# A change to a kernel

A Trainium2 kernel in raw Bass. Each change is traced through the code before it is run; then its result is given, and at the end why.

## The inputs

From the reference program:

~~~python
kernel_name = 'mk_early_fusion_d1_tok_img512_r4_073b1d'
~~~

The reference program's inputs, by name, type and shape:

~~~text
x: float32 [16, 3, 176, 208]
txt: float32 [16, 128, 128]
L0_tok_W: float32 [128, 768]
L0_tok_b: float32 [128]
L0_tok_cls_token: float32 [1, 1, 128]
L0_tok_pos_emb: float32 [1, 144, 1]
L0_attn_in_w: float32 [512, 128]
L0_attn_in_b: float32 [512]
L0_attn_conv_w: float32 [256, 1, 4]
L0_attn_conv_b: float32 [256]
L0_attn_xp_w: float32 [288, 256]
L0_attn_xp_b: float32 [288]
L0_attn_dt_w: float32 [256, 256]
L0_attn_dt_b: float32 [256]
L0_attn_A_log: float32 [256, 16]
L0_attn_D_skip: float32 [256]
L0_attn_out_w: float32 [128, 256]
L0_attn_out_b: float32 [128]
L0_attn_ln_g: float32 [128]
L0_attn_ln_b: float32 [128]
L0_ffn_Wr: float32 [128, 8]
L0_ffn_W1: float32 [8, 128, 512]
L0_ffn_b1: float32 [8, 512]
L0_ffn_W2: float32 [8, 512, 128]
L0_ffn_b2: float32 [8, 128]
~~~

## The kernel

This version passes the check below. Parts that the changes do not touch are left out, as marked.

~~~python
from contextlib import ExitStack
import concourse.bass as bass
from concourse import mybir
ALU = mybir.AluOpType
ACT = mybir.ActivationFunctionType
AX = mybir.AxisListType
F32 = mybir.dt.float32
BF16 = mybir.dt.bfloat16
I32 = mybir.dt.int32
P = 128
B = 16
NPATCH = 143
TI = NPATCH + 1
T = TI + 128
KT = 6
NH = 2
NS = 16
KC = 4
E = 8
FT = 4
CAP = 1024
CHUNK = 512
LOG_FLOOR = -13.815510557964274
LOG_EPS_HALF = 9.210340371976184
SERIES_BELOW = 1.0 / 128
NBITS = 30
S_GONE = -104.0
RANGES = [(0, 16, 16), (16, 48, 8), (64, T - 64, 2)]
V_INB, V_CB, V_DTIN, V_DTB, V_D, V_OUTB, V_LNG, V_LNB, V_EPS, V_LE, V_B1 = 0, 4, 6, 8, 10, 12, 13, 14, 15, 16, 17
V_B2 = V_B1 + E * FT
NV = V_B2 + E
def each_batch(eng, body):
    body(0, 0, True)
    body(1, 1, True)
# ... lines 35 to 50 left out
def nothing(*_):
    pass
def build_program(nc, patches, txt, tokw, tok_rows, tok_cols, vecs, inw, convw, xpw, xpb, dtw, alog, outw, wr,
                  w1, w2, ident_c, sel_c, group_c, below_c, mean_c, bits_i, bits_f, out):
    h_save = nc.dram_tensor("h_save", [P, B, T], F32, kind="Internal").ap()
    with ExitStack() as ctx:
        def sb(name, shape, dt=F32):
            return ctx.enter_context(nc.sbuf_tensor(name, shape, dt))
        def sem(name):
            return ctx.enter_context(nc.semaphore(name))
        bank = [ctx.enter_context(nc.psum_tensor(f"bank{i}", [P, 512], F32)) for i in range(8)]
        WORK = 10952
        work = sb("work", [P, WORK])
        xn = sb("xn", [P, B, T])
# ... lines 65 to 67 left out
        bc = sb("bc", [96, B, T], BF16)
        vec = sb("vec", [P, NV])
        hvec = sb("hvec", [P, NV])
        ident = sb("ident", [P, P])
        sel = sb("sel", [96, 32, P], BF16)
# ... lines 73 to 82 left out
        def view(arr, off, *shape, rows=P, dtype=F32):
            size = 1
            for d in shape:
                size *= d
            v = arr[0:rows, off:off + (size if dtype != BF16 else size // 2)]
            if dtype != F32:
                v = v.bitcast(dtype)
            names = "abcd"[:len(shape)]
            return v if len(shape) == 1 else v.rearrange(
                f"p ({' '.join(names)}) -> p {' '.join(names)}", **dict(zip(names, shape)))
# ... lines 93 to 97 left out
            def take(self, *shape, **kw):
                size = 1
                for d in shape:
                    size *= d
                v = view(work, self.off, *shape, **kw)
                self.off += size if kw.get("dtype") != BF16 else size // 2
                assert self.off <= WORK, self.off
                return v
# ... lines 106 to 111 left out
        stage_done = [sem(f"stage{k}_done") for k in range(9)]
        def fence(eng, k):
            eng.drain().then_inc(stage_done[k], 1)
            eng.wait_ge(stage_done[k], 4)
        passed = sem("passed")
        def apart(eng):
            eng.sem_inc(passed, 1)
# ... lines 119 to 127 left out
        EARLY = [(vec[:, :], vecs), (tokw_s, tokw), (tokr_s, tok_rows), (tokc_s, tok_cols), (meanm[:, :], mean_c)]
        LATE = [(ident[:, :], ident_c), (inw_s[:, :], inw), (convw_s[:, :], convw), (xpw_s[:, :, :], xpw),
# ... lines 130 to 226 left out
        SETUP = NH * (KC + 1) + 2
# ... lines 228 to 380 left out
        TILE = max(NH * g * (1 + tl) for _, tl, g in RANGES)
# ... lines 382 to 389 left out
        S = {n: sem(f"scan_{n}") for n in ("bmm", "cmm", "ccopy", "clip", "logsum", "logtail", "decay", "gate", "src",
                                           "inp", "state", "tail", "out", "added")}
        OF = {"pe": ("bmm", "cmm"), "act": ("ccopy", "decay", "gate"), "pool": ("out", "added"),
# ... lines 393 to 396 left out
        LAST = len(RANGES) - 1
# ... lines 398 to 415 left out
            def body(self, buf):
                return self.seg(buf)[:, :, 1:]
# ... lines 418 to 478 left out
            def head(x):
                until(act, "clip", x.k)
                until(act, "state", x.k - 2)
                nc.scalar.activation(x.body(s_a[x.s]), x.body(s_u), ACT.Exp).then_inc(S["decay"], 1)
                until(act, "logtail" if x.carries else "logsum", x.k)
                nc.scalar.activation(x.flat(s_L[x.s]), x.flat(s_L[x.s]), ACT.Tanh, scale=0.5,
                                     bias=vec[:, V_LE:V_LE + 1]).then_inc(S["gate"], 1)
                until(act, "cmm", x.k)
                until(act, "out", x.k - 2)
                nc.scalar.copy(s_c[x.s][:, 0:x.gb * x.tl], bank[2 + x.s][:, 0:x.gb * x.tl]).then_inc(S["ccopy"], 1)
# ... lines 489 to 516 left out
            def head(x):
                until(dve, "decay", x.k - 1)
                until(dve, "logsum", x.k - 1)
                if x.carried:
                    nc.vector.tensor_scalar(x.seg(s_u)[:, :, 0:1], x.carry(carryL).rearrange(
                        "p (s o) -> p s o", o=1), 1.0, None, ALU.mult).then_inc(s_pads, 1)
                for h in range(NH):
                    a = nc.vector.tensor_scalar(x.body_bh(s_u)[:, :, h, :], x.array(dt)[:, :, h, :],
                                                negA[:, h, bass.ds(x.n, 1)], LOG_FLOOR, ALU.mult, ALU.max)
                a.then_inc(S["clip"], 1)
                until(dve, "clip", x.k)
                until(dve, "inp", x.k - 2)
                nc.vector.tensor_tensor_scan(x.flat(s_L[x.s]), x.flat(s_mask), x.flat(s_u), 0.0, ALU.mult,
                                             ALU.add).then_inc(S["logsum"], 1)
                if x.carries:
                    until(dve, "logsum", x.k)
                    nc.vector.tensor_scalar(x.carry(carryL), x.seg(s_L[x.s])[:, :, x.tl:].rearrange(
                        "p s o -> p (s o)"), 1.0, None, ALU.mult).then_inc(S["logtail"], 1)
# ... lines 535 to 567 left out
                nc.gpsimd.tensor_tensor(x.array(xs), x.array(xs), x.body_bh(s_w[x.s]), ALU.add).then_inc(S["added"], 1)
# ... lines 569 to 629 left out
        bigx = xs[:, :, :, :].rearrange("p b h t -> p (b h t)")
        bigd = dt[:, :, :, :].rearrange("p b h t -> p (b h t)")
        bigy = dtx[:, :, :, :].rearrange("p b h t -> p (b h t)")
        lg_mm, lg_ev, lg_moved, rt_in, rt_pe, rt_dve, rt_act, rt_cand, wt_moved, w_in = (
            sem(n) for n in ("lg_mm", "lg_ev", "lg_moved", "rt_in", "rt_pe", "rt_dve", "rt_act", "rt_cand", "wt_moved",
                             "w_in"))
        lg = view(bigy, 0, B, T, rows=E)
        wrow = view(bigy, 0, B * T, rows=32)
        wq = view(bigy, B * T, B * T, rows=32, dtype=BF16)
        wsp = bc[:, :, :].rearrange("p b t -> p (b t)")
        lgr = view(bigx, 0, T)
        prob, flag, pick, ones_t = (view(bigx, T * i, T) for i in (1, 2, 3, 4))
        group, below = view(bigx, T * 5, P), view(bigx, T * 5 + P, P)
        bitI, bitF = view(bigx, T * 5 + 2 * P, NBITS, dtype=I32), view(bigx, T * 5 + 2 * P + 32, NBITS)
        sm = view(bigx, T * 5 + 2 * P + 64, 32)
        smi = sm.bitcast(I32)
        rowv = view(bigx, T * 5 + 2 * P + 96, P, rows=1)
        rowe = view(bigx, T * 5 + 3 * P + 96, E, rows=1)
        rowx = view(bigx, T * 5 + 3 * P + 96 + E, P, rows=1)
        C_MAX, C_NEG, C_SUM, C_INV, C_THR, C_CNT, C_ADD, C_CAND, C_GT, C_EQ, C_PRI, C_NEED = range(12)
        def col(c):
            return sm[:, c:c + 1]
        def coli(c):
            return smi[:, c:c + 1]
# ... lines 654 to 664 left out
        def route_sync(sp):
            sp.wait_ge(lg_ev, B)
            for e in range(E):
                sp.dma_start(lgr[e * B:(e + 1) * B, :], lg[e:e + 1, :, :]).then_inc(lg_moved, 16)
            sp.wait_ge(rt_dve, R_WEIGHTS)
            for e in range(E):
                sp.dma_start(wrow[NS + e:NS + e + 1, :].rearrange("e (b t) -> e b t", b=B),
                             pick[e * B:(e + 1) * B, :]).then_inc(wt_moved, 16)
        R_BITS = 8
        R_WEIGHTS = R_BITS + 3 * NBITS + 11
        def route_pe(pe):
            n = [0]
            def mm(out_, lhsT, rhs, ve, ac=0):
                pe.wait_ge(rt_dve, ve)
                if ac:
                    pe.wait_ge(rt_act, ac)
                n[0] += 1
                nc.tensor.matmul(out_, lhsT, rhs, start=True, stop=True).then_inc(rt_pe, 1)
            pe.wait_ge(rt_in, 16 * 4)
            pe.wait_ge(rt_dve, 2)
            nc.tensor.transpose(bank[4][0:1, 0:P], col(C_MAX), ident[:, :]).then_inc(rt_pe, 1)
            mm(bank[5][:, 0:1], rowx[:, :], ident[0:1, 0:1], 4)
            mm(bank[6][:, 0:1], group, col(C_SUM), 5, 1)
            with pe.Fori(0, NBITS) as i:
                pe.wait_ge(rt_dve, i * 3 + (R_BITS + 1))
                nc.tensor.matmul(bank[7][:, 0:1], group, col(C_CNT), start=True, stop=True).then_inc(rt_pe, 1)
            base = R_BITS + 3 * NBITS
            mm(bank[4][:, 0:1], group, col(C_GT), base + 2)
            mm(bank[5][:, 0:1], below, col(C_EQ), base + 4)
        def route_act(act):
            act.wait_ge(rt_dve, 5)
            nc.scalar.activation(prob, lgr, ACT.Exp, bias=col(C_NEG), accum_out=col(C_SUM)).then_inc(rt_act, 1)
        def route_dve(dve):
            n = [0]
            def did(ins):
                n[0] += 1
                ins.then_inc(rt_dve, 1)
                dve.wait_ge(rt_dve, n[0])
            dve.wait_ge(rt_in, 16 * 4)
            did(nc.vector.memset(ones_t, 1.0))
            dve.wait_ge(lg_moved, 16 * E)
            did(nc.vector.tensor_reduce(col(C_MAX), lgr, AX.X, ALU.max))
            dve.wait_ge(rt_pe, 1)
            did(nc.vector.tensor_reduce(rowe, bank[4][0:1, 0:P].rearrange("p (e b) -> p e b", e=E), AX.X,
                                        ALU.max))
            did(nc.vector.tensor_copy(rowx.rearrange("p (e b) -> p e b", e=E),
                                      rowe.rearrange("p (e o) -> p e o", o=1).to_broadcast([1, E, B])))
            dve.wait_ge(rt_pe, 2)
            did(nc.vector.tensor_scalar(col(C_NEG), bank[5][:, 0:1], -1.0, None, ALU.mult))
            dve.wait_ge(rt_pe, 3)
            did(nc.vector.reciprocal(col(C_INV), bank[6][:, 0:1]))
            did(nc.vector.tensor_scalar(prob, prob, col(C_INV), None, ALU.mult))
            did(nc.vector.memset(coli(C_THR), 0))
            assert n[0] == R_BITS
            with dve.Fori(0, NBITS) as i:
                nc.vector.tensor_tensor(coli(C_CAND), coli(C_THR), bitI[:, bass.ds(i, 1)],
                                        ALU.bitwise_or).then_inc(rt_cand, 1)
                dve.wait_ge(rt_cand, i + 1)
                nc.vector.tensor_scalar(flag, prob, col(C_CAND), None, ALU.is_ge, ALU.add,
                                        accum_out=col(C_CNT)).then_inc(rt_dve, 1)
                dve.wait_ge(rt_pe, i + 4)
                nc.vector.tensor_scalar(coli(C_ADD), bank[7][:, 0:1], float(CAP), bitF[:, bass.ds(i, 1)], ALU.is_ge,
                                        ALU.mult).then_inc(rt_dve, 1)
                dve.wait_ge(rt_dve, i * 3 + (R_BITS + 2))
                nc.vector.tensor_tensor(coli(C_THR), coli(C_THR), coli(C_ADD), ALU.bitwise_or).then_inc(rt_dve, 1)
                dve.wait_ge(rt_dve, i * 3 + (R_BITS + 3))
            n[0] += 3 * NBITS
            did(nc.vector.tensor_scalar(flag, prob, col(C_THR), None, ALU.is_gt))
            did(nc.vector.tensor_reduce(col(C_GT), flag, AX.X, ALU.add))
            did(nc.vector.tensor_scalar(lgr, prob, col(C_THR), None, ALU.is_equal))
            did(nc.vector.tensor_reduce(col(C_EQ), lgr, AX.X, ALU.add))
            did(nc.vector.tensor_tensor_scan(pick, ones_t, lgr, 0.0, ALU.mult, ALU.add))
            dve.wait_ge(rt_pe, 3 + NBITS + 2)
            did(nc.vector.tensor_scalar(pick, pick, bank[5][:, 0:1], bank[4][:, 0:1], ALU.add, ALU.add))
            did(nc.vector.tensor_scalar(pick, pick, float(CAP), None, ALU.is_le))
            did(nc.vector.tensor_tensor(pick, pick, lgr, ALU.mult))
            did(nc.vector.tensor_tensor(pick, pick, flag, ALU.add))
            did(nc.vector.tensor_tensor(pick, pick, prob, ALU.mult))
            did(nc.vector.memset(wrow, 0.0))
            assert n[0] == R_WEIGHTS
            dve.wait_ge(wt_moved, 16 * E)
            did(nc.vector.tensor_copy(wsp[0:32, :], wrow))
            did(nc.vector.tensor_tensor(wrow, wrow, wsp[0:32, :], ALU.subtract))
            did(nc.vector.tensor_copy(wq, wrow))
            did(nc.vector.tensor_copy(wsp[32:64, :], wq))
            did(nc.vector.tensor_tensor(wsp[64:96, :], wrow, wq, ALU.subtract))
        hid = [view(bigx, 2600 + i * FT * CHUNK, FT, CHUNK) for i in range(2)]
        w1_s = view(bigd, 0, E, FT * P)
        w2_s = view(bigd, E * FT * P, E, FT * P)
        part = [view(bigx, 2600 + 2 * FT * CHUNK + s * CHUNK, CHUNK) for s in range(2)]
        M = {n: sem(f"moe_{n}") for n in ("hid", "gelu", "out", "wmm", "oev", "scaled", "added")}
        stored = sem("stored")
        hflat = work[:, 0:B * T]
        xflat = xn[:, :, :].rearrange("p b t -> p (b t)")
        def experts(eng, before, head, tail, after):
            def chunk(c, n):
                before(c, n)
                head(c, n, 0, 0)
                for e in range(E):
                    if e + 1 < E:
                        head(c, n, e + 1, (e + 1) % 2)
                    tail(c, n, e, e % 2)
                after(c, n)
            with eng.Fori(0, B * T // CHUNK) as c:
                chunk(c, CHUNK)
            chunk(B * T // CHUNK, B * T % CHUNK)
        def tokens(arr, c, n):
            return arr[:, bass.ds(c * CHUNK, n)]
        def moe_pe(pe):
            pe.wait_ge(w_in, 32)
            def hidden(c, n, e, s):
                k = c * E + e
                for f in range(FT):
                    pe.wait_ge(M["gelu"], k * FT + (f + 1))
                    nc.tensor.matmul(bank[f][:, 0:n], w1_s[:, bass.ds(e, 1), f * P:(f + 1) * P].rearrange(
                        "p o m -> p (o m)"), tokens(xflat, c, n), start=True, stop=True).then_inc(M["hid"], 1)
            def outputs(c, n, e, s):
                k = c * E + e
                pe.wait_ge(M["scaled"], k + 1)
                nc.tensor.matmul(bank[6 + s][:, 0:n], sel[:, bass.ds(e + NS, 1), :].rearrange("p o m -> p (o m)"),
                                 tokens(wsp, c, n), start=True, stop=True).then_inc(M["wmm"], 1)
                pe.wait_ge(M["oev"], k + 1)
                for f in range(FT):
                    pe.wait_ge(M["gelu"], k * FT + (f + 1 + FT))
                    mm = nc.tensor.matmul(bank[4 + s][:, 0:n], w2_s[:, bass.ds(e, 1), f * P:(f + 1) * P].rearrange(
                        "p o m -> p (o m)"), hid[s][:, f, 0:n], start=(f == 0), stop=(f == FT - 1))
                mm.then_inc(M["out"], 1)
            pe.sem_inc(M["out"], 2)
            experts(pe, nothing, hidden, outputs, nothing)
        def moe_act(act):
            act.sem_inc(M["gelu"], FT)
            act.sem_inc(M["oev"], 2)
            def gelu(c, n, e, s):
                k = c * E + e
                act.wait_ge(M["out"], k + 1)
                for f in range(FT):
                    act.wait_ge(M["hid"], k * FT + (f + 1))
                    nc.scalar.activation(hid[s][:, f, 0:n], bank[f][:, 0:n], ACT.Gelu,
                                         bias=vec[:, bass.ds(e * FT + (V_B1 + f), 1)]).then_inc(M["gelu"], 1)
            def evict(c, n, e, s):
                k = c * E + e
                act.wait_ge(M["out"], k + 3)
                act.wait_ge(M["added"], k + 1)
                nc.scalar.activation(part[s][:, 0:n], bank[4 + s][:, 0:n], ACT.Identity,
                                     bias=vec[:, bass.ds(e + V_B2, 1)]).then_inc(M["oev"], 1)
            experts(act, nothing, gelu, evict, nothing)
        def moe_dve(dve):
            dve.sem_inc(M["scaled"], 2)
            dve.sem_inc(M["added"], 2)
            def add(c, n, e, s):
                k = c * E + e
                dve.wait_ge(M["oev"], k + 3)
                dve.wait_ge(M["wmm"], k + 1)
                nc.vector.tensor_tensor(part[s][:, 0:n], part[s][:, 0:n], bank[6 + s][:, 0:n],
                                        ALU.mult).then_inc(M["scaled"], 1)
                dve.wait_ge(M["scaled"], k + 3)
                dve.wait_ge(M["added"], k + 2)
                nc.vector.tensor_tensor(tokens(hflat, c, n), tokens(hflat, c, n), part[s][:, 0:n],
                                        ALU.add).then_inc(M["added"], 1)
            experts(dve, nothing, nothing, add, nothing)
        def moe_sync(sp):
            def store(c, n):
                sp.wait_ge(M["added"], c * E + (E + 2))
                sp.dma_start(out[:, bass.ds(c * CHUNK, n)], tokens(hflat, c, n)).then_inc(stored, 16)
            with sp.Fori(0, B * T // CHUNK) as c:
                store(c, CHUNK)
            store(B * T // CHUNK, B * T % CHUNK)
            sp.wait_ge(stored, 16 * (B * T // CHUNK + 1))
        @block.sync
        def _(sp):
            tok_sync(sp)
            sp.wait_ge(stage_done[1], 4)
            sp.dma_start(h_save, hT).then_inc(h_saved, 16)
            sp.wait_ge(stage_done[4], 4)
            sp.dma_start(hT, h_save).then_inc(h_back, 16)
            sp.wait_ge(stage_done[7], 4)
            for dst, src in ((group, group_c), (below, below_c), (bitI, bits_i), (bitF, bits_f)):
                sp.dma_start(dst, src).then_inc(rt_in, 16)
            sp.dma_start(w1_s, w1).then_inc(w_in, 16)
            sp.dma_start(w2_s, w2).then_inc(w_in, 16)
            route_sync(sp)
            moe_sync(sp)
        @block.tensor
        def _(pe):
            for k, stage in enumerate((tok_pe, ln_in.pe, conv_pe, steps_pe, scan_pe, gate_pe, ln_blk.pe, ln_moe.pe)):
                stage(pe)
                fence(pe, k)
            logits_pe(pe)
            route_pe(pe)
            fence(pe, 8)
            moe_pe(pe)
        @block.scalar
        def _(act):
            for k, stage in enumerate((tok_act, ln_in.act, conv_act, steps_act, scan_act, gate_act, ln_blk.act,
                                       ln_moe.act)):
                stage(act)
                fence(act, k)
            logits_act(act)
            route_act(act)
            fence(act, 8)
            moe_act(act)
        @block.vector
        def _(dve):
            for k, stage in enumerate((nothing, ln_in.dve, lambda e: (conv_setup_dve(e), conv_dve(e)), steps_dve,
                                       scan_dve, gate_dve, block_dve, ln_moe.dve)):
                stage(dve)
                fence(dve, k)
            route_dve(dve)
            fence(dve, 8)
            moe_dve(dve)
        @block.gpsimd
        def _(pool):
            for k, stage in enumerate((tok_pool, nothing, nothing, steps_pool, lambda e: (e.wait_ge(h_saved, 16), scan_pool(e)),
                                       nothing, nothing, nothing, nothing)):
                stage(pool)
                fence(pool, k)
def kernel(x, txt, L0_tok_W, L0_tok_b, L0_tok_cls_token, L0_tok_pos_emb, L0_attn_in_w, L0_attn_in_b, L0_attn_conv_w,
# ... lines 882 to 889 left out
    def cols(v):
        return np.asarray(v).reshape(-1, P).T
# ... lines 892 to 894 left out
    def const(v):
        return np.full((P, 1), v, f32)
# ... lines 897 to 903 left out
    sel = np.zeros((3, 32, 32, P), f32)
# ... lines 905 to 909 left out
    arrays = {
# ... lines 911 to 915 left out
        "vecs": np.concatenate([
            cols(L0_attn_in_b), cols(L0_attn_conv_b), cols(xpb[2 * NS:]), cols(L0_attn_dt_b), cols(L0_attn_D_skip),
            cols(L0_attn_out_b), cols(L0_attn_ln_g), cols(L0_attn_ln_b), const(1e-5), const(LOG_EPS_HALF),
            cols(L0_ffn_b1), cols(L0_ffn_b2)], axis=1),
# ... lines 920 to 929 left out
        "ident_c": np.eye(P, dtype=f32),
# ... lines 931 to 934 left out
        "bits_i": np.tile(bits, (P, 1)),
        "bits_f": np.tile(bits.astype(f32), (P, 1)),
    }
    nc = bacc.Bacc("TRN2", target_bir_lowering=False, num_devices=1)
    ins, aps = {}, {}
    for name, a in arrays.items():
        ins[name + "_in"] = np.ascontiguousarray(a)
        aps[name] = nc.dram_tensor(name + "_in", a.shape, mybir.dt.from_np(a.dtype), kind="ExternalInput").ap()
    out = nc.dram_tensor("out", (P, B * T), F32, kind="ExternalOutput").ap()
    build_program(nc, **aps, out=out)
    r = run_bass_kernel_spmd(nc, [ins], core_ids=[0])
    return r.results[0]["out"].reshape(P, B, T).transpose(1, 2, 0)
~~~

## The check

Each version is built for the chip and then run in the instruction-level simulator with its race detector on. The run must end, and the outputs must be finite and agree with the reference within bounds. A version can fail by a data race, a semaphore race, a deadlock, NaN or inf, wrong values, a read of memory that it has not written, or a refusal by the build. The simulator fills memory that was never written with NaN and refuses most reads of bytes that still belong to an earlier tile.

## Change 1, to the kernel above

~~~diff
--- before.py
+++ after.py
@@ -19,16 +19,20 @@
 E = 8
 FT = 4
 CAP = 1024
-CHUNK = 512
+UNIT = 512
+UNITS = E * CAP // UNIT
+TPU = UNIT // P
+NG = B * T // UNIT
+SETS = 6
 LOG_FLOOR = -13.815510557964274
 LOG_EPS_HALF = 9.210340371976184
 SERIES_BELOW = 1.0 / 128
+KB = -(-T // P)
 NBITS = 30
 S_GONE = -104.0
 RANGES = [(0, 16, 16), (16, 48, 8), (64, T - 64, 2)]
 V_INB, V_CB, V_DTIN, V_DTB, V_D, V_OUTB, V_LNG, V_LNB, V_EPS, V_LE, V_B1 = 0, 4, 6, 8, 10, 12, 13, 14, 15, 16, 17
-V_B2 = V_B1 + E * FT
-NV = V_B2 + E
+NV = V_B1 + E * FT
 def each_batch(eng, body):
     body(0, 0, True)
     body(1, 1, True)
@@ -51,8 +55,9 @@
 def nothing(*_):
     pass
 def build_program(nc, patches, txt, tokw, tok_rows, tok_cols, vecs, inw, convw, xpw, xpb, dtw, alog, outw, wr,
-                  w1, w2, ident_c, sel_c, group_c, below_c, mean_c, bits_i, bits_f, out):
+                  w1, w2, b2, ident_c, sel_c, group_c, below_c, mean_c, bits_i, bits_f, iota_c, place_c, out):
     h_save = nc.dram_tensor("h_save", [P, B, T], F32, kind="Internal").ap()
+    x_rows = nc.dram_tensor("x_rows", [B * T, P], F32, kind="Internal").ap()
     with ExitStack() as ctx:
         def sb(name, shape, dt=F32):
             return ctx.enter_context(nc.sbuf_tensor(name, shape, dt))
@@ -630,23 +635,41 @@
         bigx = xs[:, :, :, :].rearrange("p b h t -> p (b h t)")
         bigd = dt[:, :, :, :].rearrange("p b h t -> p (b h t)")
         bigy = dtx[:, :, :, :].rearrange("p b h t -> p (b h t)")
-        lg_mm, lg_ev, lg_moved, rt_in, rt_pe, rt_dve, rt_act, rt_cand, wt_moved, w_in = (
-            sem(n) for n in ("lg_mm", "lg_ev", "lg_moved", "rt_in", "rt_pe", "rt_dve", "rt_act", "rt_cand", "wt_moved",
-                             "w_in"))
+        lg_mm, lg_ev, lg_moved, rt_in, rt_pe, rt_dve, rt_act, rt_cand, place_in, b2_in, w_in = (
+            sem(n) for n in ("lg_mm", "lg_ev", "lg_moved", "rt_in", "rt_pe", "rt_dve", "rt_act", "rt_cand",
+                             "place_in", "b2_in", "w_in"))
         lg = view(bigy, 0, B, T, rows=E)
-        wrow = view(bigy, 0, B * T, rows=32)
-        wq = view(bigy, B * T, B * T, rows=32, dtype=BF16)
-        wsp = bc[:, :, :].rearrange("p b t -> p (b t)")
         lgr = view(bigx, 0, T)
         prob, flag, pick, ones_t = (view(bigx, T * i, T) for i in (1, 2, 3, 4))
-        group, below = view(bigx, T * 5, P), view(bigx, T * 5 + P, P)
-        bitI, bitF = view(bigx, T * 5 + 2 * P, NBITS, dtype=I32), view(bigx, T * 5 + 2 * P + 32, NBITS)
-        sm = view(bigx, T * 5 + 2 * P + 64, 32)
+        slotI = view(bigx, T * 5, T, dtype=I32)
+        group, below = view(bigx, T * 6, P), view(bigx, T * 6 + P, P)
+        bitI, bitF = view(bigx, T * 6 + 2 * P, NBITS, dtype=I32), view(bigx, T * 6 + 2 * P + 32, NBITS)
+        sm = view(bigx, T * 6 + 2 * P + 64, 32)
         smi = sm.bitcast(I32)
-        rowv = view(bigx, T * 5 + 2 * P + 96, P, rows=1)
-        rowe = view(bigx, T * 5 + 3 * P + 96, E, rows=1)
-        rowx = view(bigx, T * 5 + 3 * P + 96 + E, P, rows=1)
-        C_MAX, C_NEG, C_SUM, C_INV, C_THR, C_CNT, C_ADD, C_CAND, C_GT, C_EQ, C_PRI, C_NEED = range(12)
+        rowe = view(bigx, T * 6 + 2 * P + 96, E, rows=1)
+        rowx = view(bigx, T * 6 + 2 * P + 96 + E, P, rows=1)
+        C_MAX, C_NEG, C_SUM, C_INV, C_THR, C_CNT, C_ADD, C_CAND, C_GT, C_EQ = range(10)
+        m = Scratch()
+        tin = {"x": m.take(UNIT), "h": m.take(UNIT)}
+        trow = {"x": m.take(TPU, P), "h": m.take(TPU, P)}
+        gath = [m.take(TPU, P), *trow.values()]
+        xe = m.two(UNIT)
+        place = m.take(E, KB * B, SETS, dtype=BF16)
+        tokT = {n: m.take(KB, P) for n in ("lo", "hi", "w")}
+        lowx = m.take(P, dtype=BF16)
+        hot_hi = m.take(KB * B, E, dtype=BF16)
+        found = m.take(P, rows=SETS * E)
+        chosen = m.take(2, CAP // P)
+        idx = m.take(E, CAP // P, dtype=I32)
+        hot_lo = [view(bigy, i * KB * B * P // 2, KB * B, P, dtype=BF16) for i in range(2)]
+        told = [view(bigy, KB * B * P + i * KB * B * SETS * 4, KB * B, SETS, 8, dtype=BF16) for i in range(2)]
+        hid = [view(bigx, 2600 + i * FT * UNIT, FT, UNIT) for i in range(2)]
+        oute = [view(bigx, 2600 + (2 * FT + i) * UNIT, TPU, P) for i in range(2)]
+        weight = view(bigx, 2600 + (2 * FT + 2) * UNIT, E, CAP // P)
+        b2_s = view(xn[:, :, :].rearrange("p b t -> p (b t)"), 0, E, P)
+        w1_s = view(bigd, 0, E, FT * P)
+        w2_s = view(bigd, E * FT * P, E, FT * P)
+        assert CAP // P == 8 and B * T % UNIT == 256
         def col(c):
             return sm[:, c:c + 1]
         def coli(c):
@@ -666,12 +689,48 @@
             sp.wait_ge(lg_ev, B)
             for e in range(E):
                 sp.dma_start(lgr[e * B:(e + 1) * B, :], lg[e:e + 1, :, :]).then_inc(lg_moved, 16)
-            sp.wait_ge(rt_dve, R_WEIGHTS)
-            for e in range(E):
-                sp.dma_start(wrow[NS + e:NS + e + 1, :].rearrange("e (b t) -> e b t", b=B),
-                             pick[e * B:(e + 1) * B, :]).then_inc(wt_moved, 16)
+        NGA = NG + 1
+        EARLY_G = 1
+        t_cp, t_mm, t_ev, t_st = ({n: sem(f"rows_{w}_{n}") for n in "xh"} for w in ("cp", "mm", "ev", "st"))
+        source = {"x": xn[:, :, :].rearrange("p b t -> p (b t)"), "h": work[:, 0:B * T]}
+        target = {"x": x_rows, "h": out}
+        def group_cp(pool, i, n=UNIT):
+            for a in "xh":
+                if not (isinstance(i, int) and i == 0):
+                    pool.wait_ge(t_mm[a], i)
+                    apart(pool)
+                nc.gpsimd.tensor_copy(tin[a][:, 0:n], source[a][:, bass.ds(i * UNIT, n)]).then_inc(t_cp[a], 1)
+        def group_mm(pe, a, i, n=UNIT):
+            pe.wait_ge(t_cp[a], i + 1)
+            if not (isinstance(i, int) and i == 0):
+                pe.wait_ge(t_ev[a], i)
+            bk = bank[2 if a == "x" else 3]
+            for j in range(n // P):
+                t = nc.tensor.transpose(bk[:, j * P:(j + 1) * P], tin[a][:, j * P:(j + 1) * P], ident[:, :])
+            t.then_inc(t_mm[a], 1)
+        def group_ev(act, i, n=UNIT):
+            for a in "xh":
+                act.wait_ge(t_mm[a], i + 1)
+                if not (isinstance(i, int) and i == 0):
+                    act.wait_ge(t_st[a], 16 * i)
+                bk = bank[2 if a == "x" else 3]
+                nc.scalar.copy(trow[a][:, 0:n // P, :], bk[:, 0:n].rearrange("p (j c) -> p j c", c=P)).then_inc(
+                    t_ev[a], 1)
+        def group_store(sp, i, n=UNIT):
+            for a in "xh":
+                sp.wait_ge(t_ev[a], i + 1)
+                sp.dma_start(target[a][bass.ds(i * UNIT, n), :].rearrange("(j p) c -> p j c", p=P),
+                             trow[a][:, 0:n // P, :]).then_inc(t_st[a], 16)
+        def rows_pool(pool):
+            with pool.Fori(0, NG) as i:
+                group_cp(pool, i)
+            group_cp(pool, NG, B * T - NG * UNIT)
+        def rows_sync(sp):
+            with sp.Fori(0, NG) as i:
+                group_store(sp, i)
+            group_store(sp, NG, B * T - NG * UNIT)
         R_BITS = 8
-        R_WEIGHTS = R_BITS + 3 * NBITS + 11
+        R_END = R_BITS + 3 * NBITS
         def route_pe(pe):
             n = [0]
             def mm(out_, lhsT, rhs, ve, ac=0):
@@ -680,27 +739,56 @@
                     pe.wait_ge(rt_act, ac)
                 n[0] += 1
                 nc.tensor.matmul(out_, lhsT, rhs, start=True, stop=True).then_inc(rt_pe, 1)
-            pe.wait_ge(rt_in, 16 * 4)
+            for i in range(EARLY_G):
+                for a in "xh":
+                    group_mm(pe, a, i)
+            pe.wait_ge(rt_in, 16 * 5)
             pe.wait_ge(rt_dve, 2)
             nc.tensor.transpose(bank[4][0:1, 0:P], col(C_MAX), ident[:, :]).then_inc(rt_pe, 1)
             mm(bank[5][:, 0:1], rowx[:, :], ident[0:1, 0:1], 4)
             mm(bank[6][:, 0:1], group, col(C_SUM), 5, 1)
-            with pe.Fori(0, NBITS) as i:
+            def bit(i):
                 pe.wait_ge(rt_dve, i * 3 + (R_BITS + 1))
                 nc.tensor.matmul(bank[7][:, 0:1], group, col(C_CNT), start=True, stop=True).then_inc(rt_pe, 1)
-            base = R_BITS + 3 * NBITS
-            mm(bank[4][:, 0:1], group, col(C_GT), base + 2)
-            mm(bank[5][:, 0:1], below, col(C_EQ), base + 4)
+            pairs = NG - EARLY_G
+            with pe.Fori(0, pairs) as i:
+                bit(i * 2)
+                group_mm(pe, "x", i + EARLY_G)
+                bit(i * 2 + 1)
+                group_mm(pe, "h", i + EARLY_G)
+            bit(pairs * 2)
+            group_mm(pe, "x", NG, B * T - NG * UNIT)
+            bit(pairs * 2 + 1)
+            group_mm(pe, "h", NG, B * T - NG * UNIT)
+            with pe.Fori(pairs * 2 + 2, NBITS) as i:
+                bit(i)
+            mm(bank[4][:, 0:1], group, col(C_GT), R_END + 2)
+            mm(bank[5][:, 0:1], below, col(C_EQ), R_END + 4)
+            mm(bank[6][:, 0:1], below, col(C_CNT), R_END + 10)
+            pe.wait_ge(t_ev["x"], NGA)
+            pe.wait_ge(t_ev["h"], NGA)
+            for j, (src, ve) in enumerate(((prob, R_END + 10), (pick, R_END + 15), (flag, R_END + 17))):
+                pe.wait_ge(rt_dve, ve)
+                for k in range(KB):
+                    w = min(P, T - k * P)
+                    t = nc.tensor.transpose(bank[j][0:w, k * P:(k + 1) * P], src[:, k * P:k * P + w], ident[:, :])
+                t.then_inc(rt_pe, 1)
+        RT_SLOTS = 3 + NBITS + 3
         def route_act(act):
+            for i in range(EARLY_G):
+                group_ev(act, i)
             act.wait_ge(rt_dve, 5)
             nc.scalar.activation(prob, lgr, ACT.Exp, bias=col(C_NEG), accum_out=col(C_SUM)).then_inc(rt_act, 1)
+            with act.Fori(EARLY_G, NG) as i:
+                group_ev(act, i)
+            group_ev(act, NG, B * T - NG * UNIT)
         def route_dve(dve):
             n = [0]
             def did(ins):
                 n[0] += 1
                 ins.then_inc(rt_dve, 1)
                 dve.wait_ge(rt_dve, n[0])
-            dve.wait_ge(rt_in, 16 * 4)
+            dve.wait_ge(rt_in, 16 * 5)
             did(nc.vector.memset(ones_t, 1.0))
             dve.wait_ge(lg_moved, 16 * E)
             did(nc.vector.tensor_reduce(col(C_MAX), lgr, AX.X, ALU.max))
@@ -739,97 +827,213 @@
             did(nc.vector.tensor_scalar(pick, pick, float(CAP), None, ALU.is_le))
             did(nc.vector.tensor_tensor(pick, pick, lgr, ALU.mult))
             did(nc.vector.tensor_tensor(pick, pick, flag, ALU.add))
-            did(nc.vector.tensor_tensor(pick, pick, prob, ALU.mult))
-            did(nc.vector.memset(wrow, 0.0))
-            assert n[0] == R_WEIGHTS
-            dve.wait_ge(wt_moved, 16 * E)
-            did(nc.vector.tensor_copy(wsp[0:32, :], wrow))
-            did(nc.vector.tensor_tensor(wrow, wrow, wsp[0:32, :], ALU.subtract))
-            did(nc.vector.tensor_copy(wq, wrow))
-            did(nc.vector.tensor_copy(wsp[32:64, :], wq))
-            did(nc.vector.tensor_tensor(wsp[64:96, :], wrow, wq, ALU.subtract))
-        hid = [view(bigx, 2600 + i * FT * CHUNK, FT, CHUNK) for i in range(2)]
-        w1_s = view(bigd, 0, E, FT * P)
-        w2_s = view(bigd, E * FT * P, E, FT * P)
-        part = [view(bigx, 2600 + 2 * FT * CHUNK + s * CHUNK, CHUNK) for s in range(2)]
-        M = {n: sem(f"moe_{n}") for n in ("hid", "gelu", "out", "wmm", "oev", "scaled", "added")}
-        stored = sem("stored")
-        hflat = work[:, 0:B * T]
-        xflat = xn[:, :, :].rearrange("p b t -> p (b t)")
-        def experts(eng, before, head, tail, after):
-            def chunk(c, n):
-                before(c, n)
-                head(c, n, 0, 0)
-                for e in range(E):
-                    if e + 1 < E:
-                        head(c, n, e + 1, (e + 1) % 2)
-                    tail(c, n, e, e % 2)
-                after(c, n)
-            with eng.Fori(0, B * T // CHUNK) as c:
-                chunk(c, CHUNK)
-            chunk(B * T // CHUNK, B * T % CHUNK)
-        def tokens(arr, c, n):
-            return arr[:, bass.ds(c * CHUNK, n)]
+            did(nc.vector.tensor_reduce(col(C_CNT), pick, AX.X, ALU.add))
+            did(nc.vector.tensor_tensor_scan(flag, ones_t, pick, 0.0, ALU.mult, ALU.add))
+            did(nc.vector.scalar_tensor_tensor(flag, pick, -2.0 * CAP, flag, ALU.mult, ALU.add))
+            dve.wait_ge(rt_pe, RT_SLOTS)
+            did(nc.vector.tensor_scalar(slotI, flag, bank[6][:, 0:1], 2.0 * CAP - 1, ALU.add, ALU.add))
+            did(nc.vector.tensor_scalar(lgr.bitcast(I32), slotI, P - 1, None, ALU.bitwise_and))
+            did(nc.vector.tensor_copy(pick, lgr.bitcast(I32)))
+            did(nc.vector.tensor_scalar(slotI, slotI, 7, None, ALU.logical_shift_right))
+            did(nc.vector.tensor_copy(flag, slotI))
+            assert n[0] == R_END + 17
+            for name, a in tokT.items():
+                did(nc.vector.memset(a[:, KB - 1, :], 2.0 * CAP / P if name == "hi" else 0.0))
+            w = T - (KB - 1) * P
+            for j, a in enumerate((tokT["w"], tokT["lo"], tokT["hi"])):
+                dve.wait_ge(rt_pe, RT_SLOTS + 1 + j)
+                did(nc.vector.tensor_copy(a[:, 0:KB - 1, :], bank[j][:, 0:(KB - 1) * P].rearrange(
+                    "p (k c) -> p k c", c=P)))
+                did(nc.vector.tensor_copy(a[0:w, KB - 1, :], bank[j][0:w, (KB - 1) * P:KB * P]))
+            dve.wait_ge(place_in, 16)
+            wT = tokT["w"]
+            for i in range(3):
+                for k in range(KB):
+                    ins = nc.vector.tensor_copy(
+                        place[:, :, k * B:(k + 1) * B, 3 + i:4 + i].rearrange("p e b o -> p e (b o)"),
+                        wT[:, k, :].rearrange("p (e b) -> p e b", e=E))
+                did(ins)
+                if i < 2:
+                    for k in range(KB):
+                        part = place[:, :, k * B:(k + 1) * B, 3 + i:4 + i].rearrange("p e b o -> p e (b o)")
+                        ins = nc.vector.tensor_tensor(wT[:, k, :].rearrange("p (e b) -> p e b", e=E),
+                                                      wT[:, k, :].rearrange("p (e b) -> p e b", e=E), part,
+                                                      ALU.subtract)
+                    did(ins)
+        C = {n: sem(f"slot_{n}") for n in ("hi", "lo", "told", "mm", "cp", "tr", "sum", "idx")}
+        M = {n: sem(f"moe_{n}") for n in ("tr", "xe", "hid", "gelu", "out", "bias", "scaled")}
+        gathered = [sem(f"gathered{i}") for i in range(3)]
+        scattered = [sem(f"scattered{i}") for i in range(2)]
+        def hot_dve(dve, e):
+            s = e % 2
+            if e >= 2:
+                dve.wait_ge(C["mm"], e - 1)
+            if e:
+                dve.wait_ge(C["told"], e)
+            def per_tile(a, w):
+                return a[:, :, e * B:(e + 1) * B].rearrange("p k (b o) -> p k b o", o=1).to_broadcast([P, KB, B, w])
+            def over_tiles(w):
+                return lowx[:, 0:w].rearrange("p (k b w) -> p k b w", k=1, b=1).to_broadcast([P, KB, B, w])
+            nc.vector.tensor_tensor(hot_hi.rearrange("p (k b) w -> p k b w", k=KB), per_tile(tokT["hi"], 8),
+                                    over_tiles(8), ALU.is_equal).then_inc(C["hi"], 1)
+            nc.vector.tensor_tensor(hot_lo[s].rearrange("p (k b) w -> p k b w", k=KB), per_tile(tokT["lo"], P),
+                                    over_tiles(P), ALU.is_equal).then_inc(C["lo"], 1)
+            dve.wait_ge(C["hi"], e + 1)
+            nc.vector.tensor_tensor(
+                told[s],
+                hot_hi.rearrange("p t (o w) -> p t o w", o=1).to_broadcast([P, KB * B, SETS, 8]),
+                place[:, e, :, :].rearrange("p t (s o) -> p t s o", o=1).to_broadcast([P, KB * B, SETS, 8]),
+                ALU.mult).then_inc(C["told"], 1)
+        def slots_pe(pe, e):
+            s = e % 2
+            pe.wait_ge(C["lo"], e + 1)
+            pe.wait_ge(C["told"], e + 1)
+            if e:
+                pe.wait_ge(C["sum"], e)
+            for t in range(KB * B):
+                mm = nc.tensor.matmul(bank[7][0:SETS * 8, 0:P], told[s][:, t, :, :].rearrange("p s w -> p (s w)"),
+                                      hot_lo[s][:, t, :], start=(t == 0), stop=(t == KB * B - 1))
+            mm.then_inc(C["mm"], 1)
+        def slots_tr(pe, e):
+            pe.wait_ge(C["cp"], e + 1)
+            nc.tensor.transpose(bank[7][:, P:P + SETS * 8], found, ident[0:SETS * 8, 0:SETS * 8]).then_inc(C["tr"], 1)
+        def slots_act(act, e):
+            act.wait_ge(C["mm"], e + 1)
+            if e:
+                act.wait_ge(C["tr"], e)
+            nc.scalar.copy(found, bank[7][0:SETS * 8, 0:P]).then_inc(C["cp"], 1)
+        def slots_dve(dve, e):
+            dve.wait_ge(C["tr"], e + 1)
+            parts = bank[7][:, P:P + SETS * 8].rearrange("p (v s w) -> p v w s", v=2, s=3)
+            nc.vector.tensor_reduce(chosen, parts, AX.X, ALU.add).then_inc(C["sum"], 1)
+            dve.wait_ge(C["sum"], e + 1)
+            nc.vector.tensor_copy(idx[:, e, :], chosen[:, 0, :]).then_inc(C["idx"], 1)
+            nc.vector.tensor_copy(weight[:, e, :], chosen[:, 1, :]).then_inc(C["idx"], 1)
+            dve.wait_ge(C["idx"], 2 * e + 2)
+        def tile_of(u, j):
+            return u // 2, u % 2 * TPU + j
+        def moe_pool(pool):
+            def gather(u):
+                if u % 2 == 0:
+                    pool.wait_ge(C["idx"], u + 2)
+                if u >= 3:
+                    pool.wait_ge(M["tr"], u - 2)
+                for j in range(TPU):
+                    e, g = tile_of(u, j)
+                    pool.indirect_dma_start(gath[u % 3][:, j, :], None, x_rows, bass.IndirectOffsetOnAxis(
+                        ap=idx[:, e, g:g + 1], axis=0)).then_inc(gathered[u % 3], 16)
+            def scatter(u):
+                pool.wait_ge(M["scaled"], u + 1)
+                if u % 2 == 0 and u:
+                    for i in range(2):
+                        pool.wait_ge(scattered[i], 16 * TPU * (u // 2))
+                for j in range(TPU):
+                    e, g = tile_of(u, j)
+                    pool.indirect_dma_start(out, bass.IndirectOffsetOnAxis(ap=idx[:, e, g:g + 1], axis=0),
+                                            oute[u % 2][:, j, :], None, compute_op=ALU.add).then_inc(
+                                                scattered[u % 2], 16)
+            pool.wait_ge(t_st["x"], 16 * NGA)
+            pool.wait_ge(t_st["h"], 16 * NGA)
+            gather(0)
+            gather(1)
+            for u in range(UNITS):
+                if u + 2 < UNITS:
+                    gather(u + 2)
+                scatter(u)
+            for i in range(2):
+                pool.wait_ge(scattered[i], 16 * TPU * (UNITS // 2))
         def moe_pe(pe):
+            def rows_to_channels(u):
+                pe.wait_ge(gathered[u % 3], 16 * TPU * (u // 3 + 1))
+                if u:
+                    pe.wait_ge(M["xe"], u)
+                for j in range(TPU):
+                    t = nc.tensor.transpose(bank[4][:, j * P:(j + 1) * P], gath[u % 3][:, j, :], ident[:, :])
+                t.then_inc(M["tr"], 1)
+            def hidden(u):
+                pe.wait_ge(M["xe"], u + 1)
+                for f in range(FT):
+                    if u:
+                        pe.wait_ge(M["gelu"], FT * (u - 1) + f + 1)
+                    nc.tensor.matmul(bank[f][:, 0:UNIT], w1_s[:, u // 2, f * P:(f + 1) * P], xe[u % 2], start=True,
+                                     stop=True).then_inc(M["hid"], 1)
+            def outputs(u):
+                if u >= 2:
+                    pe.wait_ge(M["bias"], u - 1)
+                for j in range(TPU):
+                    for f in range(FT):
+                        if j == 0:
+                            pe.wait_ge(M["gelu"], FT * u + f + 1)
+                        mm = nc.tensor.matmul(bank[5 + u % 2][:, j * P:(j + 1) * P],
+                                              hid[u % 2][:, f, j * P:(j + 1) * P],
+                                              w2_s[:, u // 2, f * P:(f + 1) * P], start=(f == 0), stop=(f == FT - 1))
+                mm.then_inc(M["out"], 1)
+            slots_pe(pe, 0)
+            slots_tr(pe, 0)
             pe.wait_ge(w_in, 32)
-            def hidden(c, n, e, s):
-                k = c * E + e
+            rows_to_channels(0)
+            for u in range(UNITS):
+                e = (u + 3) // 2
+                finds = (u % 2 == 1 or u == 0) and e < E
+                hidden(u)
+                if u + 1 < UNITS:
+                    rows_to_channels(u + 1)
+                if finds:
+                    slots_pe(pe, e)
+                    if u == 0:
+                        slots_tr(pe, e)
+                outputs(u)
+                if finds and u:
+                    slots_tr(pe, e)
+        def moe_act(act):
+            def channels(u):
+                act.wait_ge(M["tr"], u + 1)
+                if u >= 2:
+                    act.wait_ge(M["hid"], FT * (u - 1))
+                nc.scalar.copy(xe[u % 2], bank[4][:, 0:UNIT]).then_inc(M["xe"], 1)
+            def gelu(u):
+                if u >= 2:
+                    act.wait_ge(M["out"], u - 1)
                 for f in range(FT):
-                    pe.wait_ge(M["gelu"], k * FT + (f + 1))
-                    nc.tensor.matmul(bank[f][:, 0:n], w1_s[:, bass.ds(e, 1), f * P:(f + 1) * P].rearrange(
-                        "p o m -> p (o m)"), tokens(xflat, c, n), start=True, stop=True).then_inc(M["hid"], 1)
-            def outputs(c, n, e, s):
-                k = c * E + e
-                pe.wait_ge(M["scaled"], k + 1)
-                nc.tensor.matmul(bank[6 + s][:, 0:n], sel[:, bass.ds(e + NS, 1), :].rearrange("p o m -> p (o m)"),
-                                 tokens(wsp, c, n), start=True, stop=True).then_inc(M["wmm"], 1)
-                pe.wait_ge(M["oev"], k + 1)
-                for f in range(FT):
-                    pe.wait_ge(M["gelu"], k * FT + (f + 1 + FT))
-                    mm = nc.tensor.matmul(bank[4 + s][:, 0:n], w2_s[:, bass.ds(e, 1), f * P:(f + 1) * P].rearrange(
-                        "p o m -> p (o m)"), hid[s][:, f, 0:n], start=(f == 0), stop=(f == FT - 1))
-                mm.then_inc(M["out"], 1)
-            pe.sem_inc(M["out"], 2)
-            experts(pe, nothing, hidden, outputs, nothing)
-        def moe_act(act):
-            act.sem_inc(M["gelu"], FT)
-            act.sem_inc(M["oev"], 2)
-            def gelu(c, n, e, s):
-                k = c * E + e
-                act.wait_ge(M["out"], k + 1)
-                for f in range(FT):
-                    act.wait_ge(M["hid"], k * FT + (f + 1))
-                    nc.scalar.activation(hid[s][:, f, 0:n], bank[f][:, 0:n], ACT.Gelu,
-                                         bias=vec[:, bass.ds(e * FT + (V_B1 + f), 1)]).then_inc(M["gelu"], 1)
-            def evict(c, n, e, s):
-                k = c * E + e
-                act.wait_ge(M["out"], k + 3)
-                act.wait_ge(M["added"], k + 1)
-                nc.scalar.activation(part[s][:, 0:n], bank[4 + s][:, 0:n], ACT.Identity,
-                                     bias=vec[:, bass.ds(e + V_B2, 1)]).then_inc(M["oev"], 1)
-            experts(act, nothing, gelu, evict, nothing)
+                    act.wait_ge(M["hid"], FT * u + f + 1)
+                    nc.scalar.activation(hid[u % 2][:, f, :], bank[f][:, 0:UNIT], ACT.Gelu,
+                                         bias=vec[:, V_B1 + u // 2 * FT + f:V_B1 + u // 2 * FT + f + 1]).then_inc(
+                                             M["gelu"], 1)
+            slots_act(act, 0)
+            channels(0)
+            for u in range(UNITS):
+                e = (u + 3) // 2
+                gelu(u)
+                if u + 1 < UNITS:
+                    channels(u + 1)
+                if (u % 2 == 1 or u == 0) and e < E:
+                    slots_act(act, e)
         def moe_dve(dve):
-            dve.sem_inc(M["scaled"], 2)
-            dve.sem_inc(M["added"], 2)
-            def add(c, n, e, s):
-                k = c * E + e
-                dve.wait_ge(M["oev"], k + 3)
-                dve.wait_ge(M["wmm"], k + 1)
-                nc.vector.tensor_tensor(part[s][:, 0:n], part[s][:, 0:n], bank[6 + s][:, 0:n],
-                                        ALU.mult).then_inc(M["scaled"], 1)
-                dve.wait_ge(M["scaled"], k + 3)
-                dve.wait_ge(M["added"], k + 2)
-                nc.vector.tensor_tensor(tokens(hflat, c, n), tokens(hflat, c, n), part[s][:, 0:n],
-                                        ALU.add).then_inc(M["added"], 1)
-            experts(dve, nothing, nothing, add, nothing)
-        def moe_sync(sp):
-            def store(c, n):
-                sp.wait_ge(M["added"], c * E + (E + 2))
-                sp.dma_start(out[:, bass.ds(c * CHUNK, n)], tokens(hflat, c, n)).then_inc(stored, 16)
-            with sp.Fori(0, B * T // CHUNK) as c:
-                store(c, CHUNK)
-            store(B * T // CHUNK, B * T % CHUNK)
-            sp.wait_ge(stored, 16 * (B * T // CHUNK + 1))
+            def weigh(u):
+                dve.wait_ge(M["out"], u + 1)
+                if u >= 2:
+                    dve.wait_ge(scattered[u % 2], 16 * TPU * (u // 2))
+                nc.vector.tensor_tensor(
+                    oute[u % 2], bank[5 + u % 2][:, 0:UNIT].rearrange("p (j c) -> p j c", c=P),
+                    b2_s[:, u // 2:u // 2 + 1, :].to_broadcast([P, TPU, P]), ALU.add).then_inc(M["bias"], 1)
+                dve.wait_ge(M["bias"], u + 1)
+                for j in range(TPU):
+                    e, g = tile_of(u, j)
+                    ins = nc.vector.tensor_scalar(oute[u % 2][:, j, :], oute[u % 2][:, j, :],
+                                                  weight[:, e, g:g + 1], None, ALU.mult)
+                ins.then_inc(M["scaled"], 1)
+            hot_dve(dve, 0)
+            slots_dve(dve, 0)
+            hot_dve(dve, 1)
+            slots_dve(dve, 1)
+            hot_dve(dve, 2)
+            dve.wait_ge(b2_in, 16)
+            for u in range(UNITS):
+                if u % 2 == 0 and u and u // 2 + 2 < E:
+                    hot_dve(dve, u // 2 + 2)
+                weigh(u)
+                if u % 2 == 1 and (u + 3) // 2 < E:
+                    slots_dve(dve, (u + 3) // 2)
         @block.sync
         def _(sp):
             tok_sync(sp)
@@ -837,13 +1041,18 @@
             sp.dma_start(h_save, hT).then_inc(h_saved, 16)
             sp.wait_ge(stage_done[4], 4)
             sp.dma_start(hT, h_save).then_inc(h_back, 16)
-            sp.wait_ge(stage_done[7], 4)
+            sp.wait_ge(stage_done[6], 4)
             for dst, src in ((group, group_c), (below, below_c), (bitI, bits_i), (bitF, bits_f)):
                 sp.dma_start(dst, src).then_inc(rt_in, 16)
             sp.dma_start(w1_s, w1).then_inc(w_in, 16)
             sp.dma_start(w2_s, w2).then_inc(w_in, 16)
+            sp.wait_ge(stage_done[7], 4)
+            sp.dma_start(lowx, iota_c).then_inc(rt_in, 16)
+            sp.dma_start(place.rearrange("p e t s -> p (e t s)"), place_c).then_inc(place_in, 16)
             route_sync(sp)
-            moe_sync(sp)
+            rows_sync(sp)
+            sp.wait_ge(t_cp["x"], NGA)
+            sp.dma_start(b2_s.rearrange("p e c -> p (e c)"), b2).then_inc(b2_in, 16)
         @block.tensor
         def _(pe):
             for k, stage in enumerate((tok_pe, ln_in.pe, conv_pe, steps_pe, scan_pe, gate_pe, ln_blk.pe, ln_moe.pe)):
@@ -851,7 +1060,6 @@
                 fence(pe, k)
             logits_pe(pe)
             route_pe(pe)
-            fence(pe, 8)
             moe_pe(pe)
         @block.scalar
         def _(act):
@@ -861,7 +1069,6 @@
                 fence(act, k)
             logits_act(act)
             route_act(act)
-            fence(act, 8)
             moe_act(act)
         @block.vector
         def _(dve):
@@ -870,14 +1077,15 @@
                 stage(dve)
                 fence(dve, k)
             route_dve(dve)
-            fence(dve, 8)
             moe_dve(dve)
         @block.gpsimd
         def _(pool):
             for k, stage in enumerate((tok_pool, nothing, nothing, steps_pool, lambda e: (e.wait_ge(h_saved, 16), scan_pool(e)),
-                                       nothing, nothing, nothing, nothing)):
+                                       nothing, nothing, nothing)):
                 stage(pool)
                 fence(pool, k)
+            rows_pool(pool)
+            moe_pool(pool)
 def kernel(x, txt, L0_tok_W, L0_tok_b, L0_tok_cls_token, L0_tok_pos_emb, L0_attn_in_w, L0_attn_in_b, L0_attn_conv_w,
            L0_attn_conv_b, L0_attn_xp_w, L0_attn_xp_b, L0_attn_dt_w, L0_attn_dt_b, L0_attn_A_log, L0_attn_D_skip,
            L0_attn_out_w, L0_attn_out_b, L0_attn_ln_g, L0_attn_ln_b, L0_ffn_Wr, L0_ffn_W1, L0_ffn_b1, L0_ffn_W2,
@@ -907,6 +1115,10 @@
     q = np.arange(P)
     same = q[:, None] // B == q[None] // B
     bits = (1 << np.arange(NBITS - 1, -1, -1)).astype(np.int32)
+    place = np.zeros((P, E, KB, B, SETS), f32)
+    place[..., 0] = q[:, None, None, None]
+    place[..., 1] = T * np.arange(B)
+    place[..., 2] = P * np.arange(KB)[:, None]
     arrays = {
         "patches": patches.transpose(0, 2, 1, 3),
         "txt": np.asarray(txt).transpose(2, 0, 1),
@@ -916,7 +1128,7 @@
         "vecs": np.concatenate([
             cols(L0_attn_in_b), cols(L0_attn_conv_b), cols(xpb[2 * NS:]), cols(L0_attn_dt_b), cols(L0_attn_D_skip),
             cols(L0_attn_out_b), cols(L0_attn_ln_g), cols(L0_attn_ln_b), const(1e-5), const(LOG_EPS_HALF),
-            cols(L0_ffn_b1), cols(L0_ffn_b2)], axis=1),
+            cols(L0_ffn_b1)], axis=1),
         "inw": np.asarray(L0_attn_in_w).T,
         "convw": np.asarray(L0_attn_conv_w).reshape(NH, P, KC).transpose(1, 0, 2).reshape(P, NH * KC),
         "xpw": halves(np.asarray(L0_attn_xp_w).T),
@@ -927,11 +1139,14 @@
         "wr": np.asarray(L0_ffn_Wr),
         "w1": np.asarray(L0_ffn_W1).transpose(1, 0, 2),
         "w2": np.asarray(L0_ffn_W2).reshape(E, FT, P, P).transpose(2, 0, 1, 3).reshape(P, E, FT * P),
+        "b2": np.broadcast_to(np.asarray(L0_ffn_b2).reshape(1, E * P), (P, E * P)),
         "ident_c": np.eye(P, dtype=f32),
         "sel_c": sel.reshape(96, 32, P).astype(ml_dtypes.bfloat16),
         "group_c": same.astype(f32),
         "below_c": (same & (q[:, None] < q[None])).astype(f32),
         "mean_c": np.full((P, P), 1 / P, f32),
+        "iota_c": np.tile(np.arange(P), (P, 1)).astype(ml_dtypes.bfloat16),
+        "place_c": place.reshape(P, -1).astype(ml_dtypes.bfloat16),
         "bits_i": np.tile(bits, (P, 1)),
         "bits_f": np.tile(bits.astype(f32), (P, 1)),
     }
@@ -940,7 +1155,7 @@
     for name, a in arrays.items():
         ins[name + "_in"] = np.ascontiguousarray(a)
         aps[name] = nc.dram_tensor(name + "_in", a.shape, mybir.dt.from_np(a.dtype), kind="ExternalInput").ap()
-    out = nc.dram_tensor("out", (P, B * T), F32, kind="ExternalOutput").ap()
+    out = nc.dram_tensor("out", (B * T, P), F32, kind="ExternalOutput").ap()
     build_program(nc, **aps, out=out)
     r = run_bass_kernel_spmd(nc, [ins], core_ids=[0])
-    return r.results[0]["out"].reshape(P, B, T).transpose(1, 2, 0)
+    return r.results[0]["out"].reshape(B, T, P)
~~~

### Trace

1. The diff, hunk by hunk.
   - Constants: CHUNK goes. UNIT=512, UNITS=16, TPU=4, NG=8, KB=3 and SETS=6 arrive. `vecs` loses b2.
   - Arguments: `b2`, `iota_c`, `place_c` and DRAM `x_rows` are new.
   - Views: `slotI` at 5T, routing constants at 6T, `m = Scratch()` buffers in `work`, `hot_lo`/`told` in bigy, `hid`/`oute`/`weight` in bigx, `b2_s` over xn.
   - Row movement: pool copies to `tin`, PE transposes into banks 2 and 3, ACT copies to `trow`, SP stores to `x_rows` and `out`.
   - `route_pe`, `route_act`, `route_dve`: row groups interleaved, slot numbers computed, token-major copies made.
   - MoE: one-hot search in bank 7, gathers, banks 0-6, scatter-add into `out`.
   - Block streams: fence 8 removed, constants and weights loaded after stage 6, pool runs new stages.
   - Host: `place`, `iota`, `b2`, and `out` as (B*T, P).

2. Space in float32 columns. `m` takes tin 1024, trow 1024, gath[0] 512, xe 1024, place 1152, tokT 1152, lowx 64, hot_hi 192, found 128, chosen 16, idx 64: 6352. With hT's 4352 this is 10704, under WORK=10952; the start offset of Scratch is not printed, but `take` asserts. In bigx (8704), rowx ends at 2120, hid spans 2600-6696, oute 6696-7720, weight ends at 7784. In bigy, hot_lo fills 0-6144 and told 6144-8448. The views do not collide.

3. Does the early load overwrite live data? `sp.wait_ge(stage_done[6], 4)` now precedes writes to xs and dt, while ln_moe still runs. The printed new names show nothing of ln_moe in xs or dt; its body is left out. lowx and place, which lie in `work`, wait for `stage_done[7]`.

4. Row groups. For i=0, pool copies x and h without waits, PE waits t_cp>=1, ACT waits t_mm>=1, SP waits t_ev>=1. For i=4, pool waits t_mm>=4, PE waits t_ev>=4, ACT waits t_st>=64, SP waits t_ev>=5. For i=8, 256 tokens, the waits are 8, 8, 128 and 9. tin, bank and trow are each released by the wait naming their last reader. Only one store per array is in flight, so 16*i cannot be filled by a later DMA. Bank 2 and 3 use by the logits is in left-out lines.

5. Can the interleaving stop? PE does group 0, then the route transposes, then pairs i=0..6 covering bits 0..13 and groups 1..7, then bits 14 and 15 with group 8, then 16..29. ACT does group 0, waits rt_dve>=5, runs Exp, then groups 1..8. PE's C_SUM matmul needs rt_act>=1, and Exp needs only group 0 and DVE's fifth step. SP moves the logits before the stores, and needs only lg_ev. No cycle appears. There are 16+14=30 bits.

6. Routing counts. R_END=98. The added reduce is step 108, slotI 111, lo copy 113, hi copy 115, matching the assert. PE waits 108 for prob, 113 for pick, 115 for flag. rt_pe is 1+2+30+2+1=36 at RT_SLOTS, and the three transposes give 37, 38, 39, as DVE waits. None of prob, pick or flag is rewritten after its transpose.

7. Values. For a chosen token `flag` is the inclusive row count minus 2048; adding the earlier rows' count and 2047 gives 0..1023. An unchosen token gets at least 2047, so its high part is at least 15, outside 0..7. Padding rows have high part 16. Exactly CAP are chosen per expert by the tie rule, so all slots fill. T*b is 17*b*16 with 17*b<=255, exact in bf16, as are 128*k and p. Three bf16 pieces of the weight keep it near fp32 precision. Every memory location used in `told` is written: tokT's last block is memset before the 16-row copy.

8. Operand forms. `hot_hi`, `hot_lo` and `told` each have three free dimensions after the partition, which the Trainium skill's 4-D tensor layout holds. Compute-engine inputs in SBUF begin at partition 0. Transposes are fp32 into PSUM; GpSimd touches only SBUF and DRAM. The bitwise ops take immediates 127 and 7 on int32; the skill says raw-bit mode takes them as raw patterns. The builder's encoding is not printed.

9. Bank 7. slots_pe(e) waits lo, told >=e+1 and sum>=e. slots_act reads [0:48, 0:128] after mm>=e+1; PE writes columns 128-175 after cp>=e+1; DVE reduces after tr>=e+1. The next slots_pe waits sum, so PE never meets a reader there. `found` is protected by tr>=e. The (v s w) split gives index parts 0-2 and weight parts 3-5, with partition = low part and column = high part.

10. One-hot slots. hot_dve(2) waits mm>=1 and told>=2; hot_dve(7), at DVE u=10, waits mm>=6 and told>=7. These release hot_lo, told and the single hot_hi. Is `lg`, under hot_lo[0], still read? `dve.wait_ge(lg_moved, 16 * E)` closes it.

11. Removed fence 8: what orders banks 0-6? PE reaches hidden(0) only after slots_pe(0) waited told>=1, which DVE issues after all tokT copies and all reads of banks 4-7. Banks 2 and 3 are released by `t_ev` >= 9 for both arrays. The weights wait w_in>=32. b2_s waits for t_cp["x"]>=9, and SP already waited lg_ev, so both readers of xn are finished.

12. Units. u=0: gather(0) needs idx>=2, PE makes tr=1, ACT xe=1, hidden four banks, gelu four, slots(1), then outputs(0). DVE finishes slots_dve(1) before weigh(0). Pool's gather(2) needs idx>=4, which precedes any dependence on scatter(0). u=3: gather(5) needs tr>=3; PE's slots_pe(3) needs hot_dve(3), issued at DVE u=2 before weigh(2), and sum>=3 from DVE u=1. gather(4), at pool u=2, needs idx>=6 from DVE u=1. u=15: finds is false, weigh waits scattered[1]>=448. The last search is e=7 at u=11; gather(14) at pool u=12 wants idx>=16. All are reached.

13. Buffer reuse: gath[u%3] waits tr>=u-2; xe waits hid>=4(u-1); bank f waits gelu of u-1; hid waits out>=u-1; banks 5/6 wait bias>=u-1; oute waits scattered>=64*(u//2). trow reused as gath[1], gath[2] is guarded by both t_st waits of 144. Shared DMA semaphores are always waited at the whole total issued, before another unit can add.

14. Scatter-add. Duplicated rows in flight would lose additions. Within an expert, units u and u+1 hold distinct tokens. Before each even u, pool waits both scattered semaphores for 64*(u//2), so another expert cannot overlap. The base rows of h landed before, by t_st["h"]. Eight indirect DMAs may be in flight on `out`, touching different rows; a detector counting the whole tensor for each would object, but the printed lines give no such overlap.

15. Weighing. No fault is found in the printed code. The riskiest access is the accumulating scatter to `out`, closed by `pool.wait_ge(scattered[i], 16 * TPU * (u // 2))` together with unique indices inside an expert. Left-out uncertainties are the logits banks, ln_moe's buffers and Scratch's start. The forecast is a pass, with a data race as the main alternative.

Verdict before the run: it passes the check (chance of passing: 75 in 100).

### Result

The version passed the check.

## Why change 1 passed

A near version failed with a data race:

~~~text
PsumBankConflict: PSUM bank conflict (core 0): PE WRITE(bank2) and the earlier Activation READ(bank2) both use PSUM bank 2, partitions 0-31, and nothing orders them: the earlier instruction is Activation instruction #617 and engine PE is only synchronized with Activation instructions through #616.
Prior Instruction I-2919 : ACT TensorCopy wait:S[rows_st_x]>=128 out=[dt.float32@work_set+5376:[[10952, 128], [1, 256]]] in=[dt.float32@bank2_set:[[512, 128], [1, 256]]]  update:S[rows_ev_x]++1
[cut]
~~~

From that version to this one (the hunks that bear on the fault; 6 others are left out):

~~~diff
--- before.py
+++ after.py
@@ -766,4 +766,6 @@
             mm(bank[5][:, 0:1], below, col(C_EQ), R_END + 4)
             mm(bank[6][:, 0:1], below, col(C_CNT), R_END + 10)
+            pe.wait_ge(t_ev["x"], NGA)
+            pe.wait_ge(t_ev["h"], NGA)
             for j, (src, ve) in enumerate(((prob, R_END + 10), (pick, R_END + 15), (flag, R_END + 17))):
                 pe.wait_ge(rt_dve, ve)
~~~

The change could most easily have broken at the three transposes that end `route_pe`. They write `bank[j]` for j = 0, 1, 2, and bank 2 is also the bank from which `group_ev` copies the x rows.

Inside the groups, `group_mm` for group i waits `t_ev[a]` >= i, so group 8 waits only for 8 evictions. Nothing in it waits for the ninth. `pe.wait_ge(t_ev["x"], NGA)` supplies that wait with NGA = 9. The `rt_dve` waits cannot stand in for it, because no instruction of `route_dve` depends on the ninth eviction of either array; through `rt_pe` they reach only the earlier ones.

The near version lacks the two waits. Its message names the Activation read `[1, 256]` of bank 2 with `S[rows_st_x]>=128`. That is group 8, with 256 tokens and 16*8 = 128. PE is ordered only through #616, one instruction earlier than the read. The PE write is likely the `flag` transpose, since the message does not print it.

The deciding rule is that two engines on one bank and quadrant must be ordered. The message enforces it, and the Trainium skill's PSUM page calls it a hardware error.

The h wait matters less. Bank 3 is first rewritten by `hidden(0)`, after `M["xe"]`, which ACT issues behind its last row copy (not run separately).

The trace in hindsight. The forecast was right. Step 11 decided it: "Banks 2 and 3 are released by `t_ev` >= 9 for both arrays". That is exactly the line the near version lacked. 

The near message's `work_set+5376` equals 4352+1024. This settles the start of Scratch that step 2 left open and confirms the total of 10704. Its `>=128` confirms step 4's wait for i=8.

The pass also answers step 8's doubt about encoding and step 14's about the detector, for the simulator only. Step 3 and the note on logits banks in step 4 rested on left-out lines. Step 15 named the scatter as the riskiest access, while the fault shown lay at bank 2.

To carry over. When a fence is removed and a PSUM bank passes from a copy loop to a new writer, check that the writer waits for the loop's last eviction, since a wait inside the loop covers only the one before.
